# A change to a kernel

A Trainium2 kernel in raw Bass. Each change is traced through the code before it is run; then its result is given, and at the end why.

## The inputs

From the reference program:

~~~python
kernel_name = 'mk_recurrent_d2_jaxref_r8_5fe01c'
~~~

The reference program's inputs, by name, type and shape:

~~~text
L0_attn_x: float32 [32, 256, 128]
L0_attn_time_decay: float32 [128, 1]
L0_attn_time_first: float32 [128, 1]
L0_attn_time_mix: float32 [1, 1, 128]
L0_attn_Wk: float32 [128, 128]
L0_attn_Wv: float32 [128, 128]
L0_attn_Wr: float32 [128, 128]
L0_attn_Wo: float32 [128, 128]
L0_ffn_k0: bool [256, 512]
L0_ffn_k1: bool [512, 512]
L0_ffn_k2: bool [512, 128]
L0_ffn_s0: float32 []
L0_ffn_s1: float32 []
L0_ffn_s2: float32 []
L1_attn_W_in: float32 [128, 512]
L1_attn_conv_w: float32 [256, 1, 4]
L1_attn_conv_b: float32 [256]
L1_attn_W_x: float32 [256, 288]
L1_attn_W_dt: float32 [16, 256]
L1_attn_b_dt: float32 [256]
L1_attn_W_out: float32 [256, 128]
L1_ffn_shared_up: float32 [2, 64, 128]
L1_ffn_shared_down: float32 [2, 128, 64]
L1_ffn_routed_up: float32 [16, 64, 128]
L1_ffn_routed_down: float32 [16, 128, 64]
L1_ffn_router_w: float32 [16, 128]
~~~

## The kernel

This version passes the check below. Parts that the changes do not touch are left out, as marked.

~~~python
from contextlib import ExitStack
import math
import concourse.bass as bass
from concourse import mybir
ALU = mybir.AluOpType
ACT = mybir.ActivationFunctionType
AX = mybir.AxisListType
F32 = mybir.dt.float32
F16 = mybir.dt.float16
BF16 = mybir.dt.bfloat16
U8 = mybir.dt.uint8
P = 128
EPS = 1e-5
ARENA = 23 * 1024
WK_EPS = 1e-9
K_CAP = 60.0
SP_CAP = 30.0
XS = 2.0 ** 11
W0S = 2.0 ** -4
W1S = 2.0 ** -9
FS = 4.0 * 2.0 ** 2
SEM_NAMES = """
# ... lines 23 to 32 left out
def build(nc, A, out):
    B, T, C = A["L0_attn_x"].shape
    SEQ = 512 // T
    N = SEQ * T
    J = N // P
    G = B * T // N
    F = A["L0_ffn_k0"].shape[1]
    FC = F // P
    DI = A["L1_attn_W_in"].shape[1] // 2
    IC = DI // P
    DS = A["L1_attn_W_dt"].shape[0]
    TAPS = A["L1_attn_conv_w"].shape[2]
    NR, E, _ = A["L1_ffn_routed_up"].shape
    NS = A["L1_ffn_shared_up"].shape[0]
    TOP_K = 4
    UC = (NS + NR) * E // P
    RC = NR * E // P
    RING = 4
    assert RC % RING == 0
    I_IN, I_UP, I_RW, I_WX, I_DT, I_DN, I_CW, I_CB = range(8)
    NSC = 8
    X_SC, X_IN, X_TANH, C_FAC, B_FAC, D_FAC, A_SC, F_FAC = range(8)
    x_d = A["L0_attn_x"].rearrange("b t c -> (b t) c").rearrange("(g p j) c -> g p (j c)", p=P, j=J)
    out_d = out.rearrange("b t c -> (b t) c").rearrange("(g p j) c -> g p (j c)", p=P, j=J)
    with ExitStack() as ctx:
        def sb(name, shape, dt=F32):
            return ctx.enter_context(nc.sbuf_tensor(name, shape, dt))
        sem = {n: ctx.enter_context(nc.semaphore(n)) for n in SEM_NAMES}
        bank = [ctx.enter_context(nc.psum_tensor(f"bank{i}", [P, 512], F32)) for i in range(8)]
        x_all = sb("x_all", [P, G * N])
        ident = sb("ident", [P, P])
        identb = sb("identb", [P, P], BF16)
# ... lines 65 to 106 left out
        xinv = sb("xinv", [P, 3])
        bnd = sb("bnd", [P, 2])
        fac = sb("fac", [P, 8])
        cbs = sb("cbs", [P, IC])
        cwi = sb("cwi", [P, IC])
# ... lines 112 to 114 left out
        wdH = sb("wdH", [P, IC, DI], F16)
        wdL = sb("wdL", [P, IC, DI], F16)
# ... lines 117 to 128 left out
        xh = sb("xh", [P, N], F16)
        xl = sb("xl", [P, N], F16)
# ... lines 131 to 136 left out
        xi = sb("xi", [P, IC, SEQ, T + TAPS - 1])
        pe_ = sb("pe_", [P, J, NR + TOP_K])
        arena = sb("arena", [P, ARENA])
        used = {0: 0, 1: 0}
        def tile(layer, shape, dt=F32):
            size = math.prod(shape[1:]) * (2 if dt in (F16, BF16) else 4) // 4
            flat = arena[0:shape[0], used[layer]:used[layer] + size]
            used[layer] += size
            flat = flat if dt == F32 else flat.bitcast(dt)
            names = "abcd"[:len(shape) - 1]
            if len(names) == 1:
                return flat
            return flat.rearrange(f"p ({' '.join(names)}) -> p {' '.join(names)}", **dict(zip(names, shape[1:])))
# ... lines 150 to 165 left out
        thu = tile(1, [P, IC, N])
# ... lines 167 to 171 left out
        lg = tile(1, [P, J, NR])
        mx = tile(1, [P, J])
# ... lines 174 to 180 left out
        g3 = tile(1, [P, J, 3, NR], BF16)
# ... lines 182 to 193 left out
        H = tile(1, [P, IC, N])
# ... lines 195 to 222 left out
        WA_ALL, WB_ALL = 16 * len(loads_a), 16 * len(loads_b)
# ... lines 224 to 228 left out
        UB, NB = len(up_b), len(up_b) + len(dn_b)
        assert len(up_b[-1]) == 2 and len(dn_b[-1]) == 1 + IC
        b_T, b_K, b_V, b_RX, b_Z0, b_Z1, b_S, b_F = bank
        q_T, q_Q, _, _, _, _, q_S, q_F = bank
        q_D = (bank[2], bank[3])
        q_U = (bank[4], bank[5])
        b_Z = (b_Z0, b_Z1)
        block = ctx.enter_context(nc.Block())
        def after(eng, semaphore, value):
            if not (isinstance(value, int) and value <= 0):
                eng.wait_ge(semaphore, value)
        def has(n):
            return not isinstance(n, int) or 0 <= n < G
        def at_most(n):
            return min(n, G) if isinstance(n, int) else n
        def bodies(eng, body, between=None):
            body(0)
            body(1)
            if between:
                between()
            body(2)
            with eng.Fori(3, G - 1) as n:
                body(n)
            for n in range(G - 1, G + 2):
                body(n)
        def xs_of(n):
            return x_all[:, bass.ds(n * N, N)]
        def seqs(ap):
            return ap.rearrange("p (s t) -> p s t", s=SEQ)
        @block.sync
        def _(sp):
            sp.dma_start(xs_of(0), x_d[0]).then_inc(sem["x_loaded"], 16)
            for dst, src in loads_b:
                sp.dma_start(dst, src, allow_slow_non_contiguous=dst.shape[1] == IC).then_inc(sem["wb_loaded"], 16)
            with sp.Fori(1, G) as n:
                sp.wait_ge(sem["x_loaded"], n * 16)
                sp.dma_start(xs_of(n), x_d[bass.ds(n, 1)].rearrange("g p f -> (g p) f")).then_inc(sem["x_loaded"], 16)
            with sp.Fori(0, G) as n:
                sp.wait_ge(sem["b_out"], n + 1)
                sp.dma_start(out_d[bass.ds(n, 1)].rearrange("g p f -> (g p) f"), xs_of(n)).then_inc(sem["stored"], 16)
            sp.wait_ge(sem["stored"], 16 * G)
        @block.gpsimd
        def _(pool):
# ... lines 272 to 279 left out
            def normalise(n, ph):
                pool.wait_ge(sem[ph + "stat"], n + 1)
                g.tensor_tensor(ve[:, :], mv[:, :, 1], epsc[:, :], ALU.add).then_inc(sem[ph + "vareps"], 1)
                pool.wait_ge(sem[ph + "vareps"], n + 1)
                g.tensor_tensor(rstd[:, :], ve[:, :], neghalf[:, :], ALU.pow).then_inc(sem[ph + "rstd"], 1)
                after(pool, sem[ph + "xnT"], n)
                g.tensor_tensor(xn[:, :, :], xs_of(n).rearrange("p (j c) -> p j c", j=J),
                                mv[:, :, 0:1].to_broadcast([P, J, P]), ALU.subtract).then_inc(sem[ph + "centred"], 1)
                pool.wait_ge(sem[ph + "rstd"], n + 1)
                pool.wait_ge(sem[ph + "centred"], n + 1)
                g.tensor_tensor(xn[:, :, :], xn[:, :, :], rstd[:, :].unsqueeze(2).to_broadcast([P, J, P]),
                                ALU.mult).then_inc(sem[ph + "xn"], 1)
# ... lines 292 to 318 left out
            def weights():
                g.memset(sel[:, :, :], 0.0).then_inc(sem["sel_ready"], 1)
                for b in range(3):
                    pool.wait_ge(sem["sel_ready"], b + 1)
                    v = sel[:, :, :].rearrange("k c (h e) -> k c h e", e=E)
                    g.affine_select(out=v, in_=v, compare_op=ALU.not_equal, fill=1.0, base=-NR * b,
                                    pattern=[[-(P // E), RC], [-1, P // E], [0, E]],
                                    channel_multiplier=1).then_inc(sem["sel_ready"], 1)
                g.tensor_copy(identb[:, :], ident[:, :]).then_inc(sem["ident_ready"], 1)
                pool.wait_ge(sem["absmax_ready"], NSC)
                g.partition_all_reduce(amax[:, :], amax[:, :], P, bass.bass_isa.ReduceOp.max).then_inc(sem["absmax_all"], 1)
            bodies(pool, layer0, weights)
            def low_gated(n, c):
                pool.wait_ge(sem["b_high"], RC * n + c + 1)
                r = c % RING
                g.tensor_tensor(pl[:, r, :], prod[:, r, :], ph[:, r, :], ALU.subtract).then_inc(sem["b_low"], 1)
            def layer1(n):
                f, m = n, n - 1
                ahead = has(f) and has(f + 1)
                for c in range(RC):
                    if has(m):
                        low_gated(m, c)
                    if ahead and c == 1:
                        normalise(f + 1, "b_")
                    if has(m) and c in (4, 5):
                        k = c - 4
                        pool.wait_ge(sem["b_cr"], IC * m + k + 1)
                        pool.wait_ge(sem["b_scan"], IC * m + k + 1)
                        after(pool, sem["b_s"], m)
                        g.tensor_tensor(yb[:, k, :], H[:, k, :], cr[:, k, :], ALU.mult).then_inc(sem["b_y"], 1)
                    if has(f) and c in (6, 7):
                        k = c - 6
                        pool.wait_ge(sem["b_xch"], IC * f + k + 1)
                        g.tensor_tensor(xcl[:, k, :], xc2[:, k, :], xch[:, k, :], ALU.subtract).then_inc(sem["b_xcl"], 1)
            normalise(0, "b_")
            bodies(pool, layer1)
        @block.scalar
        def _(actv):
# ... lines 357 to 367 left out
            def high(layer, n, j):
                actv.wait_ge(sem[("a_z0", "a_z1")[layer]], FC * n + j + 1)
                if layer:
                    after(actv, sem["a_f"], n)
                a.activation(hh[:, layer, j, :], b_Z[j % 2][:, :], ACT.Relu).then_inc(sem[("a_hi0", "a_hi1")[layer]], 1)
# ... lines 373 to 414 left out
            def weights():
                actv.wait_ge(sem["pow2_ready"], 1)
                for i in range(NB):
                    actv.wait_ge(sem["prep_turned"], i + 1)
                    to, sc, b = (upH, I_UP, i) if i < UB else (dnH, I_DN, i - UB)
                    w = min(UC * P - 4 * b * P, 4 * P)
                    last = a.activation(to[:, 4 * b * P:4 * b * P + w], (b_K, b_V)[i % 2][:, 0:w], ACT.Copy,
                                        scale=wsc[:, sc:sc + 1])
                    if i == UB - 1:
                        last = a.activation(rwH[:, :], (b_K, b_V)[i % 2][:, w:w + NR], ACT.Copy, scale=wsc[:, I_RW:I_RW + 1])
                    last.then_inc(sem["prep_high"], 1)
                actv.wait_ge(sem["scales_ready"], 1)
            bodies(actv, layer0, weights)
            GELU_SET, EXP_SET = "gelu_and_others", "natural_log_exp_and_others"
            def layer1(n):
                f, m, t = n, n - 1, n - 2
                if has(t):
                    actv.wait_ge(sem["b_down"], UC * (t + 1))
                    after(actv, sem["b_gp"], t)
                    a.activation(thf[:, :], q_F[:, :], ACT.Tanh, scale=fac[:, F_FAC:F_FAC + 1]).then_inc(sem["b_thf"], 1)
                if has(f):
                    actv.wait_ge(sem["b_xnT"], f + 1)
                    after(actv, sem["b_up"], UC * f)
                    a.activation(xh[:, :], q_T[:, :], ACT.Copy, scale=XS).then_inc(sem["b_xh"], 1)
                a.preload_act_table_set(EXP_SET)
                if has(m):
                    for k in range(IC):
                        actv.wait_ge(sem["b_d"], IC * m + k + 1)
                        after(actv, sem["b_delta"], IC * m)
                        a.activation(xdt[:, k, :], q_D[k][:, :], ACT.Identity, scale=fac[:, D_FAC:D_FAC + 1],
                                     bias=bdt[:, k:k + 1]).then_inc(sem["b_xdt"], 1)
                    for k in range(IC):
                        actv.wait_ge(sem["b_xdt"], IC * m + k + 1)
                        a.activation(e_[:, k, :], xdt[:, k, :], ACT.Exp).then_inc(sem["b_e"], 1)
                    actv.wait_ge(sem["b_act"], UC * m + 1)
                    after(actv, sem["b_down"], UC * m)
                    a.activation(s0h[:, :], act[:, 0, :], ACT.Copy, scale=fac[:, A_SC:A_SC + 1]).then_inc(sem["b_high0"], 1)
                for k in range(IC):
                    if has(f):
                        actv.wait_ge(sem["b_xin"], IC * f + k + 1)
                        after(actv, sem["b_conv"], IC * f * (TAPS - 1))
                        after(actv, sem["b_xc2"], IC * f)
                        a.activation(xi[:, k, :, TAPS - 1:], seqs(q_U[k][:, :]), ACT.Copy, scale=fac[:, X_IN:X_IN + 1])
                        a.activation(u[:, k, :], q_U[k][:, :], ACT.Identity, scale=cwi[:, k:k + 1],
                                     bias=cbs[:, k:k + 1]).then_inc(sem["b_u0"], 1)
                if has(f):
                    actv.wait_ge(sem["b_lg"], f + 1)
                    after(actv, sem["b_gt"], f)
                    a.activation(pe_[:, :, 0:NR], lg[:, :, :], ACT.Exp, scale=xinv[:, I_RW:I_RW + 1]).then_inc(sem["b_pe"], 1)
                if has(m):
                    actv.wait_ge(sem["b_gtT"], m + 1)
                    after(actv, sem["b_gate"], RC * m)
                    a.copy(gT[:, :].rearrange("r (p j) -> r j p", j=J),
                           q_F[0:3 * NR, 0:N // 2].bitcast(BF16).rearrange("r (j p) -> r j p", j=J)).then_inc(sem["b_gT"], 1)
                    for k in range(IC):
                        actv.wait_ge(sem["b_em"], IC * m + k + 1)
                        a.activation(e_[:, k, :], e_[:, k, :], ACT.Ln, bias=1.0).then_inc(sem["b_ln"], 1)
                a.preload_act_table_set(GELU_SET)
                if has(f):
                    for k in range(IC):
                        actv.wait_ge(sem["b_res"], IC * f + k + 1)
                        after(actv, sem["b_r2"], IC * f)
                        a.activation(th2[:, k, :], (q_T, q_S)[k][:, :], ACT.Tanh,
                                     scale=fac[:, X_TANH:X_TANH + 1]).then_inc(sem["b_thr"], 1)
                def high_xc(k):
                    actv.wait_ge(sem["b_xc2"], IC * f + k + 1)
                    after(actv, sem["b_b"], f)
                    a.activation(xch[:, k, :], xc2[:, k, :], ACT.Copy).then_inc(sem["b_xch"], 1)
                for c in range(UC):
                    if has(f):
                        actv.wait_ge(sem["b_up"], UC * f + c + 1)
                        if has(m) and c == 0:
                            actv.wait_ge(sem["b_low0"], m + 1)
                        elif has(m):
                            actv.wait_ge(sem["b_actg"], RC * m + c)
                        a.activation(act[:, c, :], q_U[c % 2][:, :], ACT.Gelu,
                                     scale=xinv[:, I_UP:I_UP + 1]).then_inc(sem["b_act"], 1)
                    if has(m) and c >= 1:
                        r = (c - 1) % RING
                        actv.wait_ge(sem["b_actg"], RC * m + c)
                        after(actv, sem["b_down"], UC * m + c + 1 - RING if c > RING else UC * m)
                        a.activation(ph[:, r, :], prod[:, r, :], ACT.Copy).then_inc(sem["b_high"], 1)
                    if has(f) and c in (3, 6):
                        k = 0 if c == 3 else 1
                        actv.wait_ge(sem["b_conv"], (IC * f + k + 1) * (TAPS - 1))
                        a.activation(thu[:, k, :], u[:, k, :], ACT.Tanh,
                                     scale=fac[:, X_SC:X_SC + 1]).then_inc(sem["b_thu"], 1)
                    if has(f) and c in (5, UC - 1):
                        high_xc(0 if c == 5 else 1)
            bodies(actv, layer1)
        @block.vector
        def _(dve):
            v = nc.vector
            steps = [0]
            def link(ins):
                steps[0] += 1
                ins.then_inc(sem["chain"], 1)
                dve.wait_ge(sem["chain"], steps[0])
            def row_stats(n):
                for j in range(J):
                    last = v.bn_stats(st[:, j, :], x_all[:, bass.ds(n * N + j * P, P)])
                last.then_inc(sem["bn_done"], 1)
            def row_moments(ready):
                for j in range(J):
                    last = v.bn_aggr(mv[:, j, :], st[:, j, :])
                last.then_inc(ready, 1)
            dve.wait_ge(sem["x_loaded"], 16)
            row_stats(0)
            dve.wait_ge(sem["bn_done"], 1)
# ... lines 524 to 544 left out
            def low(layer, n, j):
                dve.wait_ge(sem[("a_hi0", "a_hi1")[layer]], FC * n + j + 1)
                v.scalar_tensor_tensor(hl[:, layer, j, :], b_Z[j % 2][:, :], 0.0, hh[:, layer, j, :],
                                       ALU.max, ALU.subtract).then_inc(sem[("a_lo0", "a_lo1")[layer]], 1)
# ... lines 549 to 560 left out
                        dve.wait_ge(sem["bn_done"], f + 2)
# ... lines 562 to 626 left out
                def col(t, i):
                    return t[:, i:i + 1]
                def pow2_of(dst, src):
                    link(v.tensor_scalar(src, src, 1e-12, None, ALU.max))
                    link(v.tensor_scalar(dst.bitcast(mybir.dt.int32), src.bitcast(mybir.dt.int32), 0x7F800000,
                                         None, ALU.bitwise_and))
# ... lines 633 to 655 left out
                def halves(high, low, src, factor):
                    link(v.tensor_scalar(high, src, factor, None, ALU.mult))
                    return v.scalar_tensor_tensor(low, src, factor, high, ALU.mult, ALU.subtract)
# ... lines 659 to 690 left out
            def top_four(n):
                dve.wait_ge(sem["b_pe"], n + 1)
                v.reduce_sum(sm[:, :], pe_[:, :, 0:NR], AX.X).then_inc(sem["b_sum"], 1)
                for j in range(J):
                    last = v.max(top[:, j, :], pe_[:, j, 0:NR])
                last.then_inc(sem["b_top"], 1)
                dve.wait_ge(sem["b_top"], n + 1)
                v.memset(top[:, :, TOP_K:], -1.0).then_inc(sem["b_fill"], 1)
                dve.wait_ge(sem["b_sum"], n + 1)
                dve.wait_ge(sem["b_fill"], n + 1)
                v.reciprocal(rs[:, :], sm[:, :]).then_inc(sem["b_rs"], 1)
                for j in range(J):
                    last = v.match_replace(rep[:, j, :], top[:, j, :], pe_[:, j, :], 0.0)
                last.then_inc(sem["b_rep"], 1)
            def gates(n):
                dve.wait_ge(sem["b_rep"], n + 1)
                v.tensor_tensor(gt[:, :, :], pe_[:, :, 0:NR], rep[:, :, 0:NR], ALU.subtract).then_inc(sem["b_gt"], 1)
                dve.wait_ge(sem["b_gt"], n + 1)
                dve.wait_ge(sem["b_rs"], n + 1)
                v.tensor_tensor(gn[:, :, :], gt[:, :, :], rs[:, :].unsqueeze(2).to_broadcast([P, J, NR]),
                                ALU.mult).then_inc(sem["b_gn"], 1)
                dve.wait_ge(sem["b_gn"], n + 1)
                after(dve, sem["b_gtT"], n)
                v.tensor_copy(g3[:, :, 0, :], gn[:, :, :]).then_inc(sem["b_g1"], 1)
                dve.wait_ge(sem["b_g1"], n + 1)
                v.tensor_tensor(gr[:, :, :], gn[:, :, :], g3[:, :, 0, :], ALU.subtract).then_inc(sem["b_g2"], 1)
                dve.wait_ge(sem["b_g2"], n + 1)
                v.tensor_copy(g3[:, :, 1, :], gr[:, :, :]).then_inc(sem["b_g3"], 1)
                dve.wait_ge(sem["b_g3"], n + 1)
                v.tensor_tensor(g3[:, :, 2, :], gr[:, :, :], g3[:, :, 1, :], ALU.subtract).then_inc(sem["b_g4"], 1)
            def conv(n, k, t):
                i = (IC * n + k) * (TAPS - 1) + t
                if t == 0:
                    dve.wait_ge(sem["b_u0"], IC * n + k + 1)
                else:
                    dve.wait_ge(sem["b_conv"], i)
                uk = seqs(u[:, k, :])
                v.scalar_tensor_tensor(uk, xi[:, k, :, t:t + T], cw[:, k, t:t + 1], uk, ALU.mult, ALU.add)\
                    .then_inc(sem["b_conv"], 1)
            def layer1(n):
                f, m, t = n, n - 1, n - 2
                ahead = has(f) and has(f + 1)
                if has(t):
                    dve.wait_ge(sem["b_thf"], t + 1)
                    v.scalar_tensor_tensor(gp[:, :], thf[:, :], 1.0, q_F[:, :], ALU.add, ALU.mult).then_inc(sem["b_gp"], 1)
                    dve.wait_ge(sem["b_gp"], t + 1)
                    dve.wait_ge(sem["b_s"], t + 1)
                    after(dve, sem["b_sgT"], t)
                    v.scalar_tensor_tensor(sg[:, :], q_S[:, :], fac[:, F_FAC:F_FAC + 1], gp[:, :], ALU.mult,
                                           ALU.mult).then_inc(sem["b_sg"], 1)
                if has(f):
                    dve.wait_ge(sem["b_xh"], f + 1)
                    after(dve, sem["b_up"], UC * f)
                    v.scalar_tensor_tensor(xl[:, :], q_T[:, :], XS, xh[:, :], ALU.mult, ALU.subtract).then_inc(sem["b_xl"], 1)
                if has(m):
                    for k in range(IC):
                        dve.wait_ge(sem["b_e"], IC * m + k + 1)
                        v.tensor_scalar(e_[:, k, :], e_[:, k, :], math.exp(SP_CAP), None, ALU.min).then_inc(sem["b_em"], 1)
                    dve.wait_ge(sem["b_high0"], m + 1)
                    v.scalar_tensor_tensor(s0l[:, :], act[:, 0, :], fac[:, A_SC:A_SC + 1], s0h[:, :], ALU.mult,
                                           ALU.subtract).then_inc(sem["b_low0"], 1)
                if has(f):
                    lp = q_Q[:, 0:J * NR].rearrange("p (j r) -> p j r", r=NR)
                    dve.wait_ge(sem["b_rout"], f + 1)
                    v.tensor_reduce(mx[:, :], lp, AX.X, ALU.max).then_inc(sem["b_mx"], 1)
                    dve.wait_ge(sem["b_mx"], f + 1)
                    after(dve, sem["b_pe"], f)
                    v.tensor_tensor(lg[:, :, :], lp, mx[:, :].unsqueeze(2).to_broadcast([P, J, NR]),
                                    ALU.subtract).then_inc(sem["b_lg"], 1)
                if has(m):
                    for k in range(IC):
                        dve.wait_ge(sem["b_ln"], IC * m + k + 1)
                        v.tensor_tensor(delta[:, k, :], xdt[:, k, :], e_[:, k, :], ALU.max).then_inc(sem["b_delta"], 1)
                    for k in range(IC):
                        dve.wait_ge(sem["b_c"], IC * m + k + 1)
# ... lines 766 to 768 left out
                if has(t):
                    dve.wait_ge(sem["b_sgT"], t + 1)
                    v.tensor_tensor(xs_of(t), xs_of(t), q_Q[:, :], ALU.add).then_inc(sem["b_out"], 1)
                if has(f):
                    for k in range(IC):
                        dve.wait_ge(sem["b_thr"], IC * f + k + 1)
                        after(dve, sem["b_cr"], IC * f)
                        v.scalar_tensor_tensor(r2[:, k, :], th2[:, k, :], 1.0, (q_T, q_S)[k][:, :], ALU.add,
                                               ALU.mult).then_inc(sem["b_r2"], 1)
                    if ahead:
                        row_stats(f + 1)
                def activated(k):
                    dve.wait_ge(sem["b_thu"], IC * f + k + 1)
                    after(dve, sem["b_xcl"], IC * f)
                    v.scalar_tensor_tensor(xc2[:, k, :], thu[:, k, :], 1.0, u[:, k, :], ALU.add,
                                           ALU.mult).then_inc(sem["b_xc2"], 1)
                for c in range(RC):
                    if has(m):
                        dve.wait_ge(sem["b_act"], UC * m + c + 2)
                        after(dve, sem["b_low"], RC * m + c + 1 - RING if c >= RING else RC * m)
                        dve.wait_ge(sem["b_gate"], RC * m + c + 1)
                        v.tensor_tensor(prod[:, c % RING, :], act[:, c + 1, :], q_D[c % 2][:, :],
                                        ALU.mult).then_inc(sem["b_actg"], 1)
                    if has(f) and c < IC * (TAPS - 1):
                        if ahead and c == 1:
                            dve.wait_ge(sem["b_xn"], f + 1)
                            dve.wait_ge(sem["bn_done"], G + f + 2)
                        conv(f, c // (TAPS - 1), c % (TAPS - 1))
                    if ahead and c == 1:
                        row_moments(sem["b_stat"])
                    if has(m) and c == 2:
                        dve.wait_ge(sem["b_b"], m + 1)
                        for k in range(IC):
                            v.scalar_tensor_tensor(bx[:, k, :], q_T[:, :], fac[:, B_FAC:B_FAC + 1], xc2[:, k, :],
                                                   ALU.mult, ALU.mult).then_inc(sem["b_bx"], 1)
                    if has(m) and c in (3, 4):
                        k = c - 3
                        dve.wait_ge(sem["b_bx"], IC * m + k + 1)
                        dve.wait_ge(sem["b_delta"], IC * m + k + 1)
                        after(dve, sem["b_y"], IC * m)
                        for s in range(SEQ):
                            w = slice(s * T, (s + 1) * T)
                            last = v.tensor_tensor_scan(H[:, k, w], delta[:, k, w], bx[:, k, w], 0.0, ALU.mult, ALU.add)
                        last.then_inc(sem["b_scan"], 1)
                    if has(f) and c == 4:
                        activated(0)
                    if has(f) and c == 5:
                        top_four(f)
                    if has(f) and c == 6:
                        gates(f)
                    if has(f) and c == 7:
                        activated(1)
            dve.wait_ge(sem["a_x1"], G)
            dve.wait_ge(sem["a_xn"], G)
            row_stats(0)
            dve.wait_ge(sem["bn_done"], G + 1)
            row_moments(sem["b_stat"])
            bodies(dve, layer1)
        @block.tensor
        def _(pe):
            def mm(ps, lhsT, rhs, start=True, stop=True):
                return nc.tensor.matmul(ps, lhsT, rhs, start=start, stop=stop)
            def split3(ps, wh, wl, h, l):
                mm(ps, wh, h, True, False)
                mm(ps, wh, l, False, False)
                return mm(ps, wl, h, False, True)
            def turn_rows(ps):
                for j in range(J):
                    last = nc.tensor.transpose(ps[:, j::J], xn[:, j, :], ident[:, :])
                return last
            def turn_back(ps):
                for j in range(J):
                    last = nc.tensor.transpose(ps[:, j * P:(j + 1) * P], sg[:, j::J], ident[:, :])
                return last
# ... lines 843 to 849 left out
                def hidden0(j):
                    if j < 2:
                        after(pe, sem["a_lo1"], FC * m + j + 3)
                    else:
                        pe.wait_ge(sem["a_lo0"], FC * f + j - 1)
                    mm(b_Z[j % 2][:, :], w0[:, j * P:(j + 1) * P], xh[:, :], True, False)
                    mm(b_Z[j % 2][:, :], w0[:, j * P:(j + 1) * P], xl[:, :], False, True).then_inc(sem["a_z0"], 1)
                def hidden1(j):
                    if j < 2:
                        pe.wait_ge(sem["a_lo0"], FC * m + FC)
                    else:
                        pe.wait_ge(sem["a_lo1"], FC * m + j - 1)
                    for k in range(FC):
                        w = w1[:, k, j * P:(j + 1) * P]
                        mm(b_Z[j % 2][:, :], w, hh[:, 0, k, :], k == 0, False)
                        last = mm(b_Z[j % 2][:, :], w, hl[:, 0, k, :], False, k == FC - 1)
                    last.then_inc(sem["a_z1"], 1)
# ... lines 867 to 931 left out
            bodies(pe, layer0, weights)
            def xc_product(ps, wh, wl, i):
                w = slice(i * P, (i + 1) * P)
                for k in range(IC):
                    mm(ps[:, :], wh[:, k, w], xch[:, k, :], k == 0, False)
                    mm(ps[:, :], wh[:, k, w], xcl[:, k, :], False, False)
                    last = mm(ps[:, :], wl[:, k, w], xch[:, k, :], False, k == IC - 1)
                return last
            def layer1(n):
                f, m, t = n, n - 1, n - 2
                if has(f):
                    pe.wait_ge(sem["b_xn"], f + 1)
                    after(pe, sem["b_bx"], IC * m)
                    turn_rows(q_T).then_inc(sem["b_xnT"], 1)
                if has(m):
                    pe.wait_ge(sem["b_xcl"], IC * m + IC)
                    after(pe, sem["b_actg"], RC * m)
                    xc_product(q_D[0], wdH, wdL, 0).then_inc(sem["b_d"], 1)
                    pe.wait_ge(sem["b_g4"], m + 1)
                    if has(t):
                        pe.wait_ge(sem["b_gp"], t + 1)
                    xc_product(q_D[1], wdH, wdL, 1).then_inc(sem["b_d"], 1)
                    gps = q_F[0:3 * NR, 0:N // 2].bitcast(BF16)
                    for j in range(J):
                        last = nc.tensor.transpose(gps[:, j * P:(j + 1) * P], g3[:, j, :, :].rearrange("p a r -> p (a r)"),
                                                   identb[:, :])
                    last.then_inc(sem["b_gtT"], 1)
                if has(f):
                    pe.wait_ge(sem["b_xl"], f + 1)
                    if has(m):
                        pe.wait_ge(sem["b_act"], UC * m + UC)
                    for i in range(IC):
                        w = slice(i * P, (i + 1) * P)
                        split3(q_U[i][:, :], w_inH[:, w], w_inL[:, w], xh[:, :], xl[:, :]).then_inc(sem["b_xin"], 1)
                        if i == 0:
                            after(pe, sem["b_out"], t)
                            for j in range(J):
                                ps = q_Q[:, j * NR:(j + 1) * NR]
                                mm(ps, xh[:, j::J], rwH[:, :], True, False)
                                mm(ps, xl[:, j::J], rwH[:, :], False, False)
                                last = mm(ps, xh[:, j::J], rwL[:, :], False, True)
                            last.then_inc(sem["b_rout"], 1)
                if has(t):
                    pe.wait_ge(sem["b_sg"], t + 1)
                    if has(f):
                        pe.wait_ge(sem["b_lg"], f + 1)
                    else:
                        after(pe, sem["b_out"], t)
                    turn_back(q_Q).then_inc(sem["b_sgT"], 1)
                if has(m):
                    for i in range(IC):
                        if has(f):
                            pe.wait_ge(sem["b_u0"], IC * f + i + 1)
                        else:
                            pe.wait_ge(sem["b_act"], UC * m + UC)
# ... lines 987 to 991 left out
                def spread(c):
                    if c < 2:
                        pe.wait_ge(sem["b_xdt"], IC * m + c + 1)
                    else:
                        pe.wait_ge(sem["b_actg"], RC * m + c - 1)
                    mm(q_D[c % 2][:, :], sel[:, c, :], gT[:, :]).then_inc(sem["b_gate"], 1)
                def expert_in(c):
                    if c >= 2:
                        pe.wait_ge(sem["b_act"], UC * f + c - 1)
                    elif has(m):
                        pe.wait_ge(sem["b_cr"], IC * m + c + 1)
                    else:
                        pe.wait_ge(sem["b_u0"], IC * f + c + 1)
                    w = slice(c * P, (c + 1) * P)
                    split3(q_U[c % 2][:, :], upH[:, w], upL[:, w], xh[:, :], xl[:, :]).then_inc(sem["b_up"], 1)
                def expert_out(c):
                    if c:
                        pe.wait_ge(sem["b_low"], RC * m + c)
                    else:
                        pe.wait_ge(sem["b_low0"], m + 1)
                    h, l = (ph[:, (c - 1) % RING, :], pl[:, (c - 1) % RING, :]) if c else (s0h[:, :], s0l[:, :])
                    w = slice(c * P, (c + 1) * P)
                    mm(q_F[:, :], dnH[:, w], h, c == 0, False)
                    mm(q_F[:, :], dnL[:, w], h, False, False)
                    mm(q_F[:, :], dnH[:, w], l, False, c == UC - 1).then_inc(sem["b_down"], 1)
# ... lines 1017 to 1026 left out
                for c in range(RC):
# ... lines 1028 to 1030 left out
                        expert_in(c + 2)
                    if has(m) and c >= 2:
                        expert_out(c - 1)
                    if has(m) and c == 1:
                        if has(f):
                            pe.wait_ge(sem["b_r2"], IC * f + 1)
                        xc_product(q_T, wbH, wbL, 0).then_inc(sem["b_b"], 1)
                if has(m):
                    expert_out(RC - 1)
                    expert_out(RC)
                    pe.wait_ge(sem["b_y"], IC * m + IC)
                    if has(f):
                        pe.wait_ge(sem["b_r2"], IC * f + IC)
                    elif has(t):
                        pe.wait_ge(sem["b_sg"], t + 1)
# ... lines 1046 to 1049 left out
            pe.wait_ge(sem["prep_sbuf"], 1)
            pe.wait_ge(sem["ident_ready"], 2)
            pe.wait_ge(sem["sel_ready"], 4)
            bodies(pe, layer1)
_INS = ["L0_attn_x", "L0_attn_time_decay", "L0_attn_time_first", "L0_attn_time_mix", "L0_attn_Wk", "L0_attn_Wv",
        "L0_attn_Wr", "L0_attn_Wo", "L0_ffn_k0", "L0_ffn_k1", "L0_ffn_k2", "L0_ffn_s0", "L0_ffn_s1", "L0_ffn_s2",
        "L1_attn_W_in", "L1_attn_conv_w", "L1_attn_conv_b", "L1_attn_W_x", "L1_attn_W_dt", "L1_attn_b_dt",
        "L1_attn_W_out", "L1_ffn_shared_up", "L1_ffn_shared_down", "L1_ffn_routed_up", "L1_ffn_routed_down",
        "L1_ffn_router_w"]
def kernel(**inputs):
# ... lines 1060 to 1065 left out
    for name in _INS:
# ... lines 1067 to 1070 left out
        args[name] = nc.dram_tensor(f"in_{name}", a.shape, _mybir.dt.from_np(a.dtype), kind="ExternalInput").ap()
    out = nc.dram_tensor("out_0", inputs["L0_attn_x"].shape, F32, kind="ExternalOutput").ap()
# ... lines 1073 to 1076 left out
~~~

## The check

Each version is built for the chip and then run in the instruction-level simulator with its race detector on. The run must end, and the outputs must be finite and agree with the reference within bounds. A version can fail by a data race, a semaphore race, a deadlock, NaN or inf, wrong values, a read of memory that it has not written, or a refusal by the build. The simulator fills memory that was never written with NaN and refuses most reads of bytes that still belong to an earlier tile. The race detector takes semaphore waits and drains, with what follows from them, as order. Queue order serves between TensorE's matmuls and transposes, except in the row-tile case below; on another engine it does not order a compute instruction's write after an earlier compute instruction's read, whatever the distance. It also counts as data races, when nothing orders them, two engines on one PSUM bank and 32-partition quadrant, reads included; two matmuls from different row tiles of one tiling mode into one bank and quadrant; and two Pool instructions in which different Q7 cores both read or both write the same 16 partitions, the cores being counted from each operand's start partition. A wait on an engine's compute instruction covers its earlier compute instructions. Most reads of SBUF or PSUM bytes last written under another tensor's name are refused, padding included.

## Change 1, to the kernel above

~~~diff
--- before.py
+++ after.py
@@ -335,19 +335,19 @@
             def layer1(n):
                 f, m = n, n - 1
                 ahead = has(f) and has(f + 1)
+                if ahead:
+                    normalise(f + 1, "b_")
                 for c in range(RC):
                     if has(m):
                         low_gated(m, c)
-                    if ahead and c == 1:
-                        normalise(f + 1, "b_")
-                    if has(m) and c in (4, 5):
-                        k = c - 4
+                    if has(m) and c in (4, 6):
+                        k = (c - 4) // 2
                         pool.wait_ge(sem["b_cr"], IC * m + k + 1)
                         pool.wait_ge(sem["b_scan"], IC * m + k + 1)
                         after(pool, sem["b_s"], m)
                         g.tensor_tensor(yb[:, k, :], H[:, k, :], cr[:, k, :], ALU.mult).then_inc(sem["b_y"], 1)
-                    if has(f) and c in (6, 7):
-                        k = c - 6
+                    if has(f) and c in (3, 5):
+                        k = (c - 3) // 2
                         pool.wait_ge(sem["b_xch"], IC * f + k + 1)
                         g.tensor_tensor(xcl[:, k, :], xc2[:, k, :], xch[:, k, :], ALU.subtract).then_inc(sem["b_xcl"], 1)
             normalise(0, "b_")
@@ -425,6 +425,10 @@
                     last.then_inc(sem["prep_high"], 1)
                 actv.wait_ge(sem["scales_ready"], 1)
             bodies(actv, layer0, weights)
+            def turned_high(n):
+                actv.wait_ge(sem["b_xnT"], n + 1)
+                after(actv, sem["b_up"], UC * n)
+                a.activation(xh[:, :], q_T[:, :], ACT.Copy, scale=XS).then_inc(sem["b_xh"], 1)
             GELU_SET, EXP_SET = "gelu_and_others", "natural_log_exp_and_others"
             def layer1(n):
                 f, m, t = n, n - 1, n - 2
@@ -432,11 +436,19 @@
                     actv.wait_ge(sem["b_down"], UC * (t + 1))
                     after(actv, sem["b_gp"], t)
                     a.activation(thf[:, :], q_F[:, :], ACT.Tanh, scale=fac[:, F_FAC:F_FAC + 1]).then_inc(sem["b_thf"], 1)
-                if has(f):
-                    actv.wait_ge(sem["b_xnT"], f + 1)
-                    after(actv, sem["b_up"], UC * f)
-                    a.activation(xh[:, :], q_T[:, :], ACT.Copy, scale=XS).then_inc(sem["b_xh"], 1)
                 a.preload_act_table_set(EXP_SET)
+                for k in range(IC):
+                    if has(f):
+                        actv.wait_ge(sem["b_xin"], IC * f + k + 1)
+                        after(actv, sem["b_conv"], IC * f * (TAPS - 1))
+                        after(actv, sem["b_xc2"], IC * f)
+                        a.activation(xi[:, k, :, TAPS - 1:], seqs(q_U[k][:, :]), ACT.Copy, scale=fac[:, X_IN:X_IN + 1])
+                        a.activation(u[:, k, :], q_U[k][:, :], ACT.Identity, scale=cwi[:, k:k + 1],
+                                     bias=cbs[:, k:k + 1]).then_inc(sem["b_u0"], 1)
+                if has(f):
+                    actv.wait_ge(sem["b_lg"], f + 1)
+                    after(actv, sem["b_gt"], f)
+                    a.activation(pe_[:, :, 0:NR], lg[:, :, :], ACT.Exp, scale=xinv[:, I_RW:I_RW + 1]).then_inc(sem["b_pe"], 1)
                 if has(m):
                     for k in range(IC):
                         actv.wait_ge(sem["b_d"], IC * m + k + 1)
@@ -449,18 +461,6 @@
                     actv.wait_ge(sem["b_act"], UC * m + 1)
                     after(actv, sem["b_down"], UC * m)
                     a.activation(s0h[:, :], act[:, 0, :], ACT.Copy, scale=fac[:, A_SC:A_SC + 1]).then_inc(sem["b_high0"], 1)
-                for k in range(IC):
-                    if has(f):
-                        actv.wait_ge(sem["b_xin"], IC * f + k + 1)
-                        after(actv, sem["b_conv"], IC * f * (TAPS - 1))
-                        after(actv, sem["b_xc2"], IC * f)
-                        a.activation(xi[:, k, :, TAPS - 1:], seqs(q_U[k][:, :]), ACT.Copy, scale=fac[:, X_IN:X_IN + 1])
-                        a.activation(u[:, k, :], q_U[k][:, :], ACT.Identity, scale=cwi[:, k:k + 1],
-                                     bias=cbs[:, k:k + 1]).then_inc(sem["b_u0"], 1)
-                if has(f):
-                    actv.wait_ge(sem["b_lg"], f + 1)
-                    after(actv, sem["b_gt"], f)
-                    a.activation(pe_[:, :, 0:NR], lg[:, :, :], ACT.Exp, scale=xinv[:, I_RW:I_RW + 1]).then_inc(sem["b_pe"], 1)
                 if has(m):
                     actv.wait_ge(sem["b_gtT"], m + 1)
                     after(actv, sem["b_gate"], RC * m)
@@ -476,6 +476,9 @@
                         after(actv, sem["b_r2"], IC * f)
                         a.activation(th2[:, k, :], (q_T, q_S)[k][:, :], ACT.Tanh,
                                      scale=fac[:, X_TANH:X_TANH + 1]).then_inc(sem["b_thr"], 1)
+                def half_tanh(k):
+                    actv.wait_ge(sem["b_conv"], (IC * f + k + 1) * (TAPS - 1))
+                    a.activation(thu[:, k, :], u[:, k, :], ACT.Tanh, scale=fac[:, X_SC:X_SC + 1]).then_inc(sem["b_thu"], 1)
                 def high_xc(k):
                     actv.wait_ge(sem["b_xc2"], IC * f + k + 1)
                     after(actv, sem["b_b"], f)
@@ -494,13 +497,13 @@
                         actv.wait_ge(sem["b_actg"], RC * m + c)
                         after(actv, sem["b_down"], UC * m + c + 1 - RING if c > RING else UC * m)
                         a.activation(ph[:, r, :], prod[:, r, :], ACT.Copy).then_inc(sem["b_high"], 1)
+                    if has(f) and c in (0, 4):
+                        half_tanh(c // 4)
                     if has(f) and c in (3, 6):
-                        k = 0 if c == 3 else 1
-                        actv.wait_ge(sem["b_conv"], (IC * f + k + 1) * (TAPS - 1))
-                        a.activation(thu[:, k, :], u[:, k, :], ACT.Tanh,
-                                     scale=fac[:, X_SC:X_SC + 1]).then_inc(sem["b_thu"], 1)
-                    if has(f) and c in (5, UC - 1):
-                        high_xc(0 if c == 5 else 1)
+                        high_xc(0 if c == 3 else 1)
+                if has(f) and has(f + 1):
+                    turned_high(f + 1)
+            turned_high(0)
             bodies(actv, layer1)
         @block.vector
         def _(dve):
@@ -718,6 +721,10 @@
                 v.tensor_copy(g3[:, :, 1, :], gr[:, :, :]).then_inc(sem["b_g3"], 1)
                 dve.wait_ge(sem["b_g3"], n + 1)
                 v.tensor_tensor(g3[:, :, 2, :], gr[:, :, :], g3[:, :, 1, :], ALU.subtract).then_inc(sem["b_g4"], 1)
+            def turned_low(n):
+                dve.wait_ge(sem["b_xh"], n + 1)
+                after(dve, sem["b_up"], UC * n)
+                v.scalar_tensor_tensor(xl[:, :], q_T[:, :], XS, xh[:, :], ALU.mult, ALU.subtract).then_inc(sem["b_xl"], 1)
             def conv(n, k, t):
                 i = (IC * n + k) * (TAPS - 1) + t
                 if t == 0:
@@ -738,10 +745,24 @@
                     after(dve, sem["b_sgT"], t)
                     v.scalar_tensor_tensor(sg[:, :], q_S[:, :], fac[:, F_FAC:F_FAC + 1], gp[:, :], ALU.mult,
                                            ALU.mult).then_inc(sem["b_sg"], 1)
-                if has(f):
-                    dve.wait_ge(sem["b_xh"], f + 1)
-                    after(dve, sem["b_up"], UC * f)
-                    v.scalar_tensor_tensor(xl[:, :], q_T[:, :], XS, xh[:, :], ALU.mult, ALU.subtract).then_inc(sem["b_xl"], 1)
+                if ahead:
+                    dve.wait_ge(sem["b_xn"], f + 1)
+                    row_stats(f + 1)
+                if has(f):
+                    lp = q_Q[:, 0:J * NR].rearrange("p (j r) -> p j r", r=NR)
+                    if ahead:
+                        dve.wait_ge(sem["bn_done"], G + f + 2)
+                    dve.wait_ge(sem["b_rout"], f + 1)
+                    v.tensor_reduce(mx[:, :], lp, AX.X, ALU.max).then_inc(sem["b_mx"], 1)
+                    dve.wait_ge(sem["b_mx"], f + 1)
+                    after(dve, sem["b_pe"], f)
+                    v.tensor_tensor(lg[:, :, :], lp, mx[:, :].unsqueeze(2).to_broadcast([P, J, NR]),
+                                    ALU.subtract).then_inc(sem["b_lg"], 1)
+                if ahead:
+                    row_moments(sem["b_stat"])
+                if has(f):
+                    for tap in range(TAPS - 1):
+                        conv(f, 0, tap)
                 if has(m):
                     for k in range(IC):
                         dve.wait_ge(sem["b_e"], IC * m + k + 1)
@@ -749,14 +770,6 @@
                     dve.wait_ge(sem["b_high0"], m + 1)
                     v.scalar_tensor_tensor(s0l[:, :], act[:, 0, :], fac[:, A_SC:A_SC + 1], s0h[:, :], ALU.mult,
                                            ALU.subtract).then_inc(sem["b_low0"], 1)
-                if has(f):
-                    lp = q_Q[:, 0:J * NR].rearrange("p (j r) -> p j r", r=NR)
-                    dve.wait_ge(sem["b_rout"], f + 1)
-                    v.tensor_reduce(mx[:, :], lp, AX.X, ALU.max).then_inc(sem["b_mx"], 1)
-                    dve.wait_ge(sem["b_mx"], f + 1)
-                    after(dve, sem["b_pe"], f)
-                    v.tensor_tensor(lg[:, :, :], lp, mx[:, :].unsqueeze(2).to_broadcast([P, J, NR]),
-                                    ALU.subtract).then_inc(sem["b_lg"], 1)
                 if has(m):
                     for k in range(IC):
                         dve.wait_ge(sem["b_ln"], IC * m + k + 1)
@@ -775,11 +788,10 @@
                         after(dve, sem["b_cr"], IC * f)
                         v.scalar_tensor_tensor(r2[:, k, :], th2[:, k, :], 1.0, (q_T, q_S)[k][:, :], ALU.add,
                                                ALU.mult).then_inc(sem["b_r2"], 1)
-                    if ahead:
-                        row_stats(f + 1)
                 def activated(k):
                     dve.wait_ge(sem["b_thu"], IC * f + k + 1)
                     after(dve, sem["b_xcl"], IC * f)
+                    after(dve, sem["b_bx"], IC * f)
                     v.scalar_tensor_tensor(xc2[:, k, :], thu[:, k, :], 1.0, u[:, k, :], ALU.add,
                                            ALU.mult).then_inc(sem["b_xc2"], 1)
                 for c in range(RC):
@@ -789,20 +801,15 @@
                         dve.wait_ge(sem["b_gate"], RC * m + c + 1)
                         v.tensor_tensor(prod[:, c % RING, :], act[:, c + 1, :], q_D[c % 2][:, :],
                                         ALU.mult).then_inc(sem["b_actg"], 1)
-                    if has(f) and c < IC * (TAPS - 1):
-                        if ahead and c == 1:
-                            dve.wait_ge(sem["b_xn"], f + 1)
-                            dve.wait_ge(sem["bn_done"], G + f + 2)
-                        conv(f, c // (TAPS - 1), c % (TAPS - 1))
-                    if ahead and c == 1:
-                        row_moments(sem["b_stat"])
-                    if has(m) and c == 2:
+                    if has(f) and c < TAPS - 1:
+                        conv(f, 1, c)
+                    if has(m) and c == 1:
                         dve.wait_ge(sem["b_b"], m + 1)
                         for k in range(IC):
                             v.scalar_tensor_tensor(bx[:, k, :], q_T[:, :], fac[:, B_FAC:B_FAC + 1], xc2[:, k, :],
                                                    ALU.mult, ALU.mult).then_inc(sem["b_bx"], 1)
-                    if has(m) and c in (3, 4):
-                        k = c - 3
+                    if has(m) and c in (3, 5):
+                        k = (c - 3) // 2
                         dve.wait_ge(sem["b_bx"], IC * m + k + 1)
                         dve.wait_ge(sem["b_delta"], IC * m + k + 1)
                         after(dve, sem["b_y"], IC * m)
@@ -810,19 +817,20 @@
                             w = slice(s * T, (s + 1) * T)
                             last = v.tensor_tensor_scan(H[:, k, w], delta[:, k, w], bx[:, k, w], 0.0, ALU.mult, ALU.add)
                         last.then_inc(sem["b_scan"], 1)
-                    if has(f) and c == 4:
-                        activated(0)
-                    if has(f) and c == 5:
+                    if has(f) and c in (2, 4):
+                        activated((c - 2) // 2)
+                    if has(f) and c == 6:
                         top_four(f)
-                    if has(f) and c == 6:
+                    if has(f) and c == 7:
                         gates(f)
-                    if has(f) and c == 7:
-                        activated(1)
+                if ahead:
+                    turned_low(f + 1)
             dve.wait_ge(sem["a_x1"], G)
             dve.wait_ge(sem["a_xn"], G)
             row_stats(0)
             dve.wait_ge(sem["bn_done"], G + 1)
             row_moments(sem["b_stat"])
+            turned_low(0)
             bodies(dve, layer1)
         @block.tensor
         def _(pe):
@@ -940,23 +948,6 @@
             def layer1(n):
                 f, m, t = n, n - 1, n - 2
                 if has(f):
-                    pe.wait_ge(sem["b_xn"], f + 1)
-                    after(pe, sem["b_bx"], IC * m)
-                    turn_rows(q_T).then_inc(sem["b_xnT"], 1)
-                if has(m):
-                    pe.wait_ge(sem["b_xcl"], IC * m + IC)
-                    after(pe, sem["b_actg"], RC * m)
-                    xc_product(q_D[0], wdH, wdL, 0).then_inc(sem["b_d"], 1)
-                    pe.wait_ge(sem["b_g4"], m + 1)
-                    if has(t):
-                        pe.wait_ge(sem["b_gp"], t + 1)
-                    xc_product(q_D[1], wdH, wdL, 1).then_inc(sem["b_d"], 1)
-                    gps = q_F[0:3 * NR, 0:N // 2].bitcast(BF16)
-                    for j in range(J):
-                        last = nc.tensor.transpose(gps[:, j * P:(j + 1) * P], g3[:, j, :, :].rearrange("p a r -> p (a r)"),
-                                                   identb[:, :])
-                    last.then_inc(sem["b_gtT"], 1)
-                if has(f):
                     pe.wait_ge(sem["b_xl"], f + 1)
                     if has(m):
                         pe.wait_ge(sem["b_act"], UC * m + UC)
@@ -971,6 +962,19 @@
                                 mm(ps, xl[:, j::J], rwH[:, :], False, False)
                                 last = mm(ps, xh[:, j::J], rwL[:, :], False, True)
                             last.then_inc(sem["b_rout"], 1)
+                if has(m):
+                    pe.wait_ge(sem["b_xcl"], IC * m + IC)
+                    after(pe, sem["b_actg"], RC * m)
+                    xc_product(q_D[0], wdH, wdL, 0).then_inc(sem["b_d"], 1)
+                    pe.wait_ge(sem["b_g4"], m + 1)
+                    if has(t):
+                        pe.wait_ge(sem["b_gp"], t + 1)
+                    xc_product(q_D[1], wdH, wdL, 1).then_inc(sem["b_d"], 1)
+                    gps = q_F[0:3 * NR, 0:N // 2].bitcast(BF16)
+                    for j in range(J):
+                        last = nc.tensor.transpose(gps[:, j * P:(j + 1) * P], g3[:, j, :, :].rearrange("p a r -> p (a r)"),
+                                                   identb[:, :])
+                    last.then_inc(sem["b_gtT"], 1)
                 if has(t):
                     pe.wait_ge(sem["b_sg"], t + 1)
                     if has(f):
@@ -1031,10 +1035,17 @@
                         expert_in(c + 2)
                     if has(m) and c >= 2:
                         expert_out(c - 1)
-                    if has(m) and c == 1:
+                    if has(m) and c == 0:
                         if has(f):
                             pe.wait_ge(sem["b_r2"], IC * f + 1)
                         xc_product(q_T, wbH, wbL, 0).then_inc(sem["b_b"], 1)
+                if has(f) and has(f + 1):
+                    pe.wait_ge(sem["b_xn"], f + 2)
+                    if has(m):
+                        pe.wait_ge(sem["b_bx"], IC * m + IC)
+                    else:
+                        pe.wait_ge(sem["b_r2"], IC * f + 1)
+                    turn_rows(q_T).then_inc(sem["b_xnT"], 1)
                 if has(m):
                     expert_out(RC - 1)
                     expert_out(RC)
@@ -1050,6 +1061,8 @@
             pe.wait_ge(sem["prep_sbuf"], 1)
             pe.wait_ge(sem["ident_ready"], 2)
             pe.wait_ge(sem["sel_ready"], 4)
+            pe.wait_ge(sem["b_xn"], 1)
+            turn_rows(q_T).then_inc(sem["b_xnT"], 1)
             bodies(pe, layer1)
 _INS = ["L0_attn_x", "L0_attn_time_decay", "L0_attn_time_first", "L0_attn_time_mix", "L0_attn_Wk", "L0_attn_Wv",
         "L0_attn_Wr", "L0_attn_Wo", "L0_ffn_k0", "L0_ffn_k1", "L0_ffn_k2", "L0_ffn_s0", "L0_ffn_s1", "L0_ffn_s2",
~~~

### Trace

1. Hunks in order.
 - Pool `layer1`: `normalise(f + 1)` moves to the top; `yb` goes to c 4/6, `xcl` to c 3/5.
 - ACT: `turned_high` (q_T to `xh`) moves to the end of the trip before, with a prologue call; `xi`/`u`/`pe_` go before `xdt`; `half_tanh` at c 0/4; `high_xc` at c 3/6.
 - DVE: `turned_low` (`xl`) likewise at the end; `row_stats`, router maximum, `row_moments`, `conv(f, 0, *)` go early; conv 1 at c 0..2; bx at c 1; scans at c 3/5; `activated` at c 2/4 with a new `b_bx` wait; `top_four`/`gates` at c 6/7.
 - PE: `xin`/router before the `wdH` product; B product at c 0; `turn_rows` after the c loop, with a prologue call.
 No shape, buffer or semaphore is new. PE lines 987-991, 1017-1026, 1028-1030, 1046-1049 and DVE 766-768 are left out; only printed lines decide.

2. Pool first. Can `normalise(f+1)` at the top starve `low_gated`? It waits `b_stat` >= f+2. DVE gives that in trip f after `b_rout` f+1, from PE's opening products. Those wait `b_xl` f+1, `b_act` UC*m+UC and `b_out` t, all from trip f-1 or before. No Pool work of trip f is needed.
 Its `xn` write waits `b_xnT` f+1, which is `turn_rows` of f at the end of PE trip f-1. In trip 0 that is the prologue turn, count 1. `ve` and `rstd` are rewritten only after `b_stat` f+2, and DVE passed `b_xn` f+1 before it, so the previous multiply had finished.

3. Statistics. `row_stats(f+1)` overwrites `st`, which `bn_aggr` of f read on the same queue. `dve.wait_ge(sem["b_xn"], f + 1)` stands before it, and that count follows `b_stat` f+1, the inc on the last `bn_aggr`. `mv` is rewritten by `row_moments` after the same wait, which covers Pool's reads. `bn_done` must reach G+f+2: G from layer 0, one for chunk 0, then f+1 more. At f = G-1 all are skipped by `ahead`.

4. q_T by tenant, trip f with m. The turned x is written at the end of trip f-1. ACT reads it, then DVE after `b_xh`. PE's opening wait on `b_xl` f+1 therefore covers both readers before the later `b_res` product. `th2` reads, then r2; the B product waits `b_r2` IC*f+1. bx reads after `b_b` m+1. The next turn waits `b_bx` IC*m+IC; r2 of k = 0 stands earlier on DVE, and th2 came before r2. At n = 0 the turn waits `b_r2` 1, enough since there is no B product. At n = G there is no turn, and `b_xcl` IC*m+IC leads back through `b_xch` and `b_xc2` to DVE work after r2 and bx of trip G-1. No two engines meet in this bank.

5. `xh`/`xl` rewritten a trip early: do PE's reads still run? `after(actv, sem["b_up"], UC * n)` with n = f+1 wants every `expert_in` of f, and earlier PE uses of `xh` precede those. `xl` has the same wait as well as `b_xh`. DVE's read of `xh` for the old `xl` is covered because PE waited for that `b_xl`. In the prologue, `b_xnT` 1 follows PE's layer-0 work and `b_xn` 1.

6. `xc2`: activated(0) now runs at c 2. Readers of m are bx (c 1, waited by the new `after(dve, sem["b_bx"], IC * f)`, IC*f = IC*m+IC), Pool's xcl (`b_xcl` IC*f), and ACT's xch, which precedes xcl. `xch` is rewritten after `b_b` f, the last PE product on m's xch; the C product is earlier on PE. `xcl` follows `b_xch`, inheriting that order.
 `thu` is rewritten at ACT c 0 after `b_conv` (IC*f+1)*(TAPS-1), later on DVE than xc2 of f-1.

7. conv counts. `i` runs conv 0 taps, then conv 1 taps, still the issue order, so the `b_conv` values hold. `u` and `xi` are rewritten after `b_conv` and `b_xc2` of all earlier trips; xc2 waited `b_thu`, so ACT's own read of `u` is covered too. `conv(f, 0, 0)` waits `b_u0`; ACT issues u0 before it waits `b_lg`, and DVE gives `b_lg` before conv. No loop.

8. bx at c 1 overwrites what the scan at c 5 read one trip earlier, on one DVE queue. `b_b` m+1 follows PE's end-of-trip wait `b_y`, which Pool gives after `b_scan`. The H write has `after(dve, sem["b_y"], IC * m)`. `delta` follows `b_ln`, from ACT after `b_em`, itself later on DVE than the scans.

9. Router buffers. `mx` of f is rewritten after lg of f-1: `top_four(f-1)` waited `b_pe`, which waited `b_lg`. `pe_` waits `b_gt` f, from c 7 of the previous trip. g3 waits `b_gtT` n. q_Q: the router product waits `b_out` t; `turn_back` waits `b_lg` f+1. For the first trips `b_xl` from the end of DVE's earlier trip covers the lg reads.

10. Ring for deadlock with RC = 8, UC = 9 (the products at c+1 and the c 7 branches fit this). DVE c 0 needs gate 1; PE c 0 needs r2, which comes before DVE's loop. ACT c 3 `high_xc(0)` needs DVE c 2, which needs thu from ACT c 0. ACT c 4 tanh needs conv 1 from DVE c 2; DVE c 4 needs that tanh and low 1. Pool c 3 takes low 4, which needs ACT's ph at c 4, then xch 0 from ACT c 3. ACT c 5 needs `b_down` UC*m+2, so low 1. Pool c 5 xcl needs ACT c 6, which needs DVE c 5 (actg 6) and xc2 of c 4; ACT c 6 also needs low 2 through `expert_out(2)`. Pool has passed these lows. ACT c 8 needs `expert_out(4)`, so low 4.
 After the loops: `turn_rows` needs `b_xn` f+2, done early; then xh, then xl. PE's `expert_out(6)` before it needs low 6, which waits only on ACT c 6. Nothing waits on the later `expert_out(7)` and `(8)` within this chain.

11. PE reorder: `xin` first needs q_U free. `b_act` UC*m+UC covers the Gelu reads, and the C product there still waits `b_u0`. At n = 0 `b_xl` 1 follows ACT's and DVE's layer-0 queues. The `gps` transposes keep `b_gp` t+1 and `b_g4`; gates at DVE c 7 of trip m needs nothing of trip n.
 Activation functions keep their preload sides: Exp after `EXP_SET`, Tanh after `GELU_SET`; the Trainium skill states that copy appears in every set, so `turned_high` is safe there.

12. Weighing: every moved access has a wait on the printed lines, and no cycle appears. The riskiest is the early `xc2` write against bx's read on the same engine, closed by `after(dve, sem["b_bx"], IC * f)`; next is the early turn into q_T, closed by `b_bx` IC*m+IC. What remains is risk in the omitted PE lines. The forecast is a pass.

Verdict before the run: it passes the check (chance of passing: 85 in 100).

### Result

The version passed the check.

## Why change 1 passed

A near version failed with a data race:

~~~text
RaceCondition: Single-core race (core 0)
WRITE(arena) without proper synchronization with prior op READ(arena) which is DVE instruction #607, but this WRITE is only synchronized with DVE instructions through #606.
Prior Instruction I-1981 : DVE TensorScalarPtr wait:S[b_b]>=1 out=[dt.float32@arena_set+20188:[[23552, 128], [1, 512]]] in=[dt.float32@bank0_set:[[512, 128], [1, 512]], dt.float32@fac_set+4:[[8, 128], [1, 1]], dt.float32@arena_set+2048:[[23552, 128], [1, 512]]] op0=AluOpType.mult reverse0=False op1=AluOpType.mult reverse1=False apply_transpose=False is_tensor_scalar_addr=False is_scalar_tensor_tensor=True is_tensor_tensor_scan=False negate_second_output=False  update:S[b_bx]++1
[cut]
~~~

From that version to this one:

~~~diff
--- before.py
+++ after.py
@@ -792,4 +792,5 @@
                     dve.wait_ge(sem["b_thu"], IC * f + k + 1)
                     after(dve, sem["b_xcl"], IC * f)
+                    after(dve, sem["b_bx"], IC * f)
                     v.scalar_tensor_tensor(xc2[:, k, :], thu[:, k, :], 1.0, u[:, k, :], ALU.add,
                                            ALU.mult).then_inc(sem["b_xc2"], 1)
~~~

The place most likely to break is `xc2`. `activated` moves from c 4/7 to c 2/4, while the bx product that reads the old `xc2` now sits at c 1 on the same engine. Before `activated(0)` writes `xc2`, `after(dve, sem["b_bx"], IC * f)` waits until both bx products of chunk m have finished, since IC * f = IC * m + IC.

The near version lacked exactly that line. Its message names the earlier op as a DVE multiply-multiply waiting on `S[b_b]>=1`, reading `bank0_set`, `fac_set+4` and arena offset 2048, and incrementing `b_bx`: the bx product. The unsynchronized write is not printed in full; it is `xc2` in `activated`: the bx product's arena input is `xc2`, no other printed line writes `xc2`, and the added wait stands right before that write. The write was covered through DVE #606, but the read is #607.

The deciding rule is the check's: outside TensorE, queue order does not order a compute instruction's write after an earlier compute instruction's read. The other waits in `activated(0)`, `b_thu` and `b_xcl`, do not reach the bx reads.

In the kernel before the change, more work stood between bx at c 2 and `activated(0)` at c 4. Likely the scan's `b_bx` wait at c 3 and c 4 (`IC * m + k + 1`, reaching IC * m + 2 before `activated(0)`) gave the order there.

The trace in hindsight. The forecast was right. Step 6 decided it: it lists bx among the readers of `xc2` and closes it with the new `b_bx` wait, which the near version's message confirms as needed. Step 10 took RC = 8 and UC = 9 as a guess fitting the printed branches, and steps 4, 6, 10 and 11 lean on left-out PE lines around the C product and `b_res`. The pass settles, for the simulator, the doubts about deadlock and about the early turn into q_T; hardware was not run.

To carry over. When a write on VectorE is moved closer to an earlier same-engine read of that buffer, check that a wait which reaches the last such read, or an explicit drain, still stands before the write; the wait that gave the order may have stood in the code jumped over.
